# A change to a kernel

A Trainium2 kernel in raw Bass. Each change is traced through the code before it is run; then its result is given, and at the end why.

## The inputs

From the reference program:

~~~python
kernel_name = 'mk_adaln_attn_ffn_d2_seqx_r8_b4e510'
~~~

The reference program's inputs, by name, type and shape:

~~~text
x: float32 [4, 256, 256]
fside_BxSxS_0: float32 [4, 256, 256]
cond_512: float32 [4, 64]
L0_cond_w: float32 [256]
L0_cond_u: float32 [256]
L0_attn_Wq: float32 [256, 256]
L0_attn_bq: float32 [256]
L0_attn_Wk: float32 [256, 256]
L0_attn_bk: float32 [256]
L0_attn_Wv: float32 [256, 256]
L0_attn_bv: float32 [256]
L0_attn_Wo: float32 [256, 256]
L0_attn_bo: float32 [256]
L0_cond2_w: float32 [256]
L0_cond2_u: float32 [256]
L0_ffn_weight: bfloat16 [256, 256]
L1_cond_w: float32 [256]
L1_cond_u: float32 [256]
L1_attn_w_project: float32 [768, 256]
L1_attn_w_out: float32 [256, 256]
L1_cond2_w: float32 [256]
L1_cond2_u: float32 [256]
L1_ffn_wg_router: float32 [32, 256]
L1_ffn_w_gate: float32 [32, 256, 176]
L1_ffn_w_up: float32 [32, 256, 176]
L1_ffn_w_down: float32 [32, 176, 256]
L1_ffn_ws_gate: float32 [256, 352]
L1_ffn_ws_up: float32 [256, 352]
L1_ffn_ws_down: float32 [352, 256]
~~~

## The kernel

This version passes the check below. Parts that the changes do not touch are left out, as marked.

~~~python
from contextlib import ExitStack
import concourse.bass as bass
from concourse import mybir
P = 128
F32 = mybir.dt.float32
F32R = mybir.dt.float32r
BF16 = mybir.dt.bfloat16
I32 = mybir.dt.int32
U32 = mybir.dt.uint32
ACT = mybir.ActivationFunctionType
ALU = mybir.AluOpType
AX = mybir.AxisListType
B, T, C, TD = 4, 256, 256, 64
TOK = B * T
NC = C // P
NT = TOK // P
HEADS, HD = 16, 16
SLOT = 32
HPT = P // SLOT
QUADS = HEADS // HPT
PAIRS = HEADS // 2
RING = 4
LAG = 3
CONDS = 4
HI, LO = 0, 1
PRODUCTS = ((HI, HI), (HI, LO), (LO, HI))
E, TOPK, F, FS = 32, 6, 176, 352
CAP = 2 * (TOK * TOPK // E)
CT = CAP // P
GT = T // P
GROUPS = NT // GT
ROWS = E * CAP
GU = 3 * P
FR = F - P
FH = P // 2
FST = -(-FS // P)
RINGE = 4
LEFT = C
WEIGHTS = C + 1
RW = C + 1 + E
E4M3_MAX = 448.0
V_W, V_U = 0, CONDS * NC
V_BQ, V_BK = 2 * CONDS * NC, 2 * CONDS * NC + NC
V_BO, V_BV = V_BK + NC, V_BK + 2 * NC
V_MASK = V_BV + NC
V_N = V_MASK + 2
def build(nc, A, out):
    ctx = ExitStack()
    with ctx:
        def sb(name, shape, dt=F32):
            return ctx.enter_context(nc.sbuf_tensor(name, shape, dt))
        def ps(name, shape, dt=F32):
            return ctx.enter_context(nc.psum_tensor(name, shape, dt))
        sems = {}
        def sem(name):
            if name not in sems:
                sems[name] = ctx.enter_context(nc.semaphore(name))
            return sems[name]
        x = sb("x", [P, NC, TOK])
        side = sb("side", [P, NC, TOK])
        c_all = sb("c_all", [P, NC, TOK])
# ... lines 62 to 78 left out
        last = sb("last", [P, 2, NC])
# ... lines 80 to 88 left out
        S = ps("S", [P, HPT, 512])
        TB = ps("TB", [P, 2, 512])
        PJ = ps("PJ", [P, 512])
        OB = ps("OB", [P, 512])
# ... lines 93 to 100 left out
        x8m = sb("x8m", [P, NC, TOK])
# ... lines 102 to 123 left out
        mask = sb("mask", [P, NT, E])
        y_weight = sb("y_weight", [P, RINGE, CT])
        y_token = sb("y_token", [P, RINGE, CT], U32)
        sg = sb("sg", [P, 2, 512])
        early = ExitStack()
        def sb_early(name, shape, dt=F32):
            return early.enter_context(nc.sbuf_tensor(name, shape, dt))
# ... lines 131 to 134 left out
        both = sb_early("both", [P, 2, NC, T])
        nd = sb_early("nd", [P, 2, NC, T])
        rden = sb_early("rden", [P, 2, NC, T])
        wq = [sb_early(f"wq{l}", [P, NC, C]) for l in range(2)]
        wk = [sb_early(f"wk{l}", [P, NC, C]) for l in range(2)]
        wv = [sb_early(f"wv{l}", [P, NC, C]) for l in range(2)]
        wo = [sb_early(f"wo{l}", [P, NC, C]) for l in range(2)]
        early.close()
        wgu_s = sb("wgu_s", [P, 2, 2, NC, GU])
        wd_s = sb("wd_s", [P, 2, 2, 2, C])
        xgT = sb("xgT", [P, 2, 2, NC, CAP])
        hidden_s = sb("hidden_s", [P, 2, 2, 2, CAP])
        x_tok = sb("x_tok", [P, NT, RW])
        def over(t, lo, *shape):
            names = "abcd"[:len(t.shape) - 1]
            flat = t[tuple([slice(None)] * len(t.shape))].rearrange(f"p {' '.join(names)} -> p ({' '.join(names)})")
            n = 1
            for d in shape:
                n *= d
            names = "abcd"[:len(shape)]
            return flat[:, lo:lo + n].rearrange(f"p ({' '.join(names)}) -> p {' '.join(names)}",
                                                **dict(zip(names, shape)))
        w8f = over(c_all, 0, NC, C)
        w8m = over(c_all, NC * C, NC, C)
        chosen = over(prob, 0, NT, TOPK, E)
        base = over(side, 0, NT, C)
        hs = over(probT, 0, FST, 512)
        xg = over(ratio, 0, RINGE, CT, RW)
        wgu = over(ratio, RINGE * CT * RW, RINGE, NC, GU)
        wd = over(x8m, 0, RINGE, 2, C)
        sil = over(ek, 3072, 2, CAP)
        hidden_f = over(c_all, 0, 2, CAP)
        ye_sb = over(sig, 0, 2, CT, C)
        xe_rows = nc.dram_tensor("xe_rows", [ROWS, RW], F32).ap()
        block = ctx.enter_context(nc.Block())
        SPL = T // P
        HALVES = ((0, slice(0, P)), (1, slice(P, 3 * P)))
        def ratios_of(L, b, last):
            n = 1 + 2 * b + L * (2 * B)
            if L == 0:
                return ((1, b, n, 1), (2, 0, n + 1, 0)) if last else ((0, b + 1, n, 1), (1, b, n + 1, 0))
            return ((3, b, n, 1),) if last else ((2, b + 1, n, 1), (3, b, n + 1, 0))
        AT = (dict(key=0, den=1, forward=2, backward=2, refine=3, done=3, bonus=1, num=2, inverse=2),
              dict(key=4, den=5, forward=6, backward=6, refine=7, done=7, bonus=5, num=6, inverse=6))
        RESIDUAL_AT = 2
        SCORING, PLACING = 13, 6
        def settle(eng, who):
            eng.sem_inc(sem(f"settled_{who}"), 1)
        def fast(ap):
            return ap.bitcast(F32R)
        def tok(b):
            return bass.ds(b * T, T)
        @block.sync
        def _(eng):
            eng.dma_start(vec[:, :], A["vec"]).then_inc(sem("vec_in"), 16)
            eng.dma_start(cond[:, :, :], A["cond"].rearrange("(o b) t -> o b t", o=1).broadcast_to([P, B, TD])).then_inc(sem("cond_in"), 16)
            eng.dma_start(x[:, :, :], A["x"]).then_inc(sem("x_in"), 16)
            eng.dma_start(side[:, :, 0:T], A["side"][:, :, 0:T]).then_inc(sem("side_in"), 16)
            eng.dma_start(side[:, :, T:], A["side"][:, :, T:]).then_inc(sem("side_rest_in"), 16)
            eng.dma_start(w8raw[:, :, :], A["w8"]).then_inc(sem("w8_in"), 16)
            eng.dma_start(ident[:, :], A["ident"]).then_inc(sem("const_in"), 16)
            eng.dma_start(ident_b[:, :], A["ident_b"]).then_inc(sem("const_in"), 16)
            eng.dma_start(causal_b[:, :], A["causal"]).then_inc(sem("const_in"), 16)
            for l in range(2):
                for n, w in (("wq", wq), ("wk", wk), ("wv", wv), ("wo", wo)):
                    eng.dma_start(w[l][:, :, :], A[f"{n}{l}"]).then_inc(sem(f"w{l}_in"), 16)
            for n, t in (("w_router", w_router), ("ws_gu", ws_gu), ("ws_d", ws_d), ("tri", tri_b), ("ones", ones_b),
                         ("expert_of", expert_of), ("left", left)):
                eng.dma_start(t[tuple([slice(None)] * len(t.shape))], A[n]).then_inc(sem("moe_in"), 16)
            eng.wait_ge(sem("zeros_made"), 1)
            n = 4
            flat = xe_rows.rearrange("(n p r) c -> n p r c", n=n, p=P)
            for i in range(n):
                eng.dma_start(flat[i], x8m[:, 0:1, 0:RW].broadcast_to([P, ROWS // (n * P), RW]))\
                   .then_inc(sem("slots_zeroed"), 16)
            def load_weights(e, j, first):
                if not first:
                    eng.wait_ge(sem("wgu_low"), e - RINGE + 1)
                eng.dma_start(wgu[:, j, :, :], A["wgu"][bass.ds(e, 1)].rearrange("e p k n -> (e p) k n"))\
                   .then_inc(sem(f"wgu_in{j}"), 16)
                if not first:
                    eng.wait_ge(sem("wd_low"), e - RINGE + 1)
                eng.dma_start(wd[:, j, :, :], A["wd"][bass.ds(e, 1)].rearrange("e p k n -> (e p) k n"))\
                   .then_inc(sem(f"wd_in{j}"), 16)
            def load_rows(e, j, first):
                if not first:
                    eng.wait_ge(sem("y_to"), 2 * (e - RINGE + 1))
                    eng.wait_ge(sem("x_turned"), NC * (e - RINGE + 1))
                eng.dma_start(xg[:, j, :, :], xe_rows[bass.ds(e * CAP, CAP), :].rearrange("(t p) c -> p t c", p=P))\
                   .then_inc(sem(f"xg_in{j}"), 16)
            eng.wait_ge(sem("c3_made"), B)
            for j in range(RINGE):
                load_weights(j, j, True)
            eng.wait_ge(sem("scattered"), 16 * NT * TOPK)
            for j in range(RINGE):
                load_rows(j, j, True)
            for t in range(NT):
                eng.wait_ge(sem("base_made"), t + 1)
                eng.dma_start(out[t * P:(t + 1) * P, :], base[:, t, :]).then_inc(sem("base_stored"), 16)
            with eng.Fori(0, E // RINGE - 1, 1) as g:
                for j in range(RINGE):
                    load_rows((g + 1) * RINGE + j, j, False)
                    load_weights((g + 1) * RINGE + j, j, False)
            eng.wait_ge(sem("added"), 16 * CT * E)
        @block.gpsimd
        def _(eng):
            eng.memset(v_sb[:, :, :, :], 0.0).then_inc(sem("v_zeroed"), 1)
            eng.memset(x8m[:, 0, :], 0.0).then_inc(sem("zeros_made"), 1)
            def bonus(b, n, buf):
                eng.wait_ge(sem("bonus_exp"), n + 1)
                settle(eng, "pool")
                eng.tensor_tensor(eu[:, buf, 1, :, :], eu[:, buf, 0, :, :], side[:, :, tok(b)], ALU.mult)\
                   .then_inc(sem("bonus_made"), 1)
            def numerator(n, buf):
                eng.wait_ge(sem("bonus_made"), n + 1)
                if not (isinstance(n, int) and n == 0):
                    eng.wait_ge(sem("ratio_made"), n)
                eng.wait_ge(sem("backward"), 2 * n + 2)
                settle(eng, "pool")
                eng.tensor_tensor(nd[:, 1, :, :], both[:, 1, :, :], eu[:, buf, 1, :, :], ALU.add)\
                   .then_inc(sem("num_made"), 1)
            def normalise(L, v, j):
                eng.wait_ge(sem(f"rtotal_{L}"), v + 1)
                settle(eng, "pool")
                for h in range(2):
                    for st, cols in HALVES:
                        p = prob[:, j % RING, h, cols]
                        ins = eng.tensor_scalar(p, p, rtotal[:, j % RING, st, h:h + 1], 1.0, ALU.mult, ALU.mult)
                ins.then_inc(sem(f"normal_{L}"), 1)
# ... lines 264 to 269 left out
            def attention(L):
                for v in range(LAG - 1):
                    normalise(L, v, v)
                def batch(b, last):
                    for j in range(PAIRS):
                        if j < PAIRS - LAG + 1 or not last:
                            normalise(L, b * PAIRS + j + LAG - 1, j + LAG - 1)
                        for r, (i, bb, n, buf) in enumerate(ratios_of(L, b, last)):
                            if j == AT[r]["bonus"]:
                                bonus(bb, n, buf)
                            if j == AT[r]["num"]:
                                numerator(n, buf)
                with eng.Fori(0, B - 1, 1) as b:
                    batch(b, False)
                batch(B - 1, True)
# ... lines 285 to 288 left out
            for b in range(B):
                eng.wait_ge(sem("y8_made"), b + 1)
                eng.tensor_tensor(x[:, :, tok(b)], x[:, :, tok(b)], y8[:, :, tok(b)], ALU.add).then_inc(sem("x_res_8"), 1)
            attention(1)
            eng.wait_ge(sem("slots_zeroed"), 64)
            for t in range(NT):
                eng.wait_ge(sem("weights_made"), t // GT + 1)
                eng.wait_ge(sem("slots_made"), t // GT + 1)
                eng.wait_ge(sem("x_tok_made"), t + 1)
                for k in range(TOPK):
                    eng.indirect_dma_start(xe_rows, bass.IndirectOffsetOnAxis(slot_i[:, t, k:k + 1], 0),
                                           x_tok[:, t, :], None, bounds_check=ROWS - 1, oob_is_err=False)\
                       .then_inc(sem("scattered"), 16)
            def low(e, j):
                eng.wait_ge(sem("w_hi"), 2 * e + 1)
                settle(eng, "pool")
                eng.tensor_tensor(fast(wgu_s[:, j % 2, LO, :, :]), wgu[:, j, :, :], wgu_s[:, j % 2, HI, :, :], ALU.subtract)\
                   .then_inc(sem("wgu_low"), 1)
            def add(e, j):
                eng.wait_ge(sem("y_out"), e + 1)
                if not (isinstance(e, int) and e == 0):
                    eng.wait_ge(sem("added"), 16 * CT * e)
                settle(eng, "pool")
                for t in range(CT):
                    eng.indirect_dma_start(out, bass.IndirectOffsetOnAxis(y_token[:, j, t:t + 1], 0),
                                           ye_sb[:, j % 2, t, :], None, bounds_check=TOK - 1, oob_is_err=False,
                                           compute_op=ALU.add).then_inc(sem("added"), 16)
            low(0, 0)
            low(1, 1)
            low(2, 2)
            eng.wait_ge(sem("base_stored"), 16 * NT)
            def group(g, last):
                for j in range(RINGE):
                    e = g * RINGE + j
                    if not (last and j >= RINGE - 3):
                        low(e + 3, (j + 3) % RINGE)
                    add(e, j)
            group(0, False)
            with eng.Fori(1, E // RINGE - 1, 1) as g:
                group(g, False)
            group(E // RINGE - 1, True)
        @block.scalar
        def _(eng):
            eng.wait_ge(sem("tf_sum"), 1)
            eng.activation(tf[:, :], tf[:, :], ACT.Sigmoid).then_inc(sem("tf_made"), 1)
            eng.wait_ge(sem("x_in"), 16)
            eng.activation(sig[:, :, :], x[:, :, :], ACT.Sigmoid).then_inc(sem("sig_made"), 1)
            eng.preload_act_table_set("natural_log_exp_and_others")
            eng.wait_ge(sem("vec_in"), 16)
            eng.activation(ew[:, :], vec[:, V_W:V_W + CONDS * NC], ACT.Exp).then_inc(sem("ew_made"), 1)
# ... lines 339 to 342 left out
            def bonus_exp(n, buf):
                eng.wait_ge(sem("bonus_arg"), n + 1)
                eng.activation(eu[:, buf, 0, :, :], eu[:, buf, 1, :, :], ACT.Exp).then_inc(sem("bonus_exp"), 1)
            def inverse(n):
                eng.wait_ge(sem("den_capped"), n + 1)
                eng.activation(rden[:, 1, :, :], rden[:, 0, :, :], ACT.Ln).then_inc(sem("den_ln"), 1)
                eng.wait_ge(sem("den_ln"), n + 1)
                eng.activation(rden[:, 1, :, :], rden[:, 1, :, :], ACT.Exp, scale=-1.0).then_inc(sem("den_inv"), 1)
# ... lines 351 to 364 left out
            def turned_out(L, v, j):
                eng.wait_ge(sem(f"turned_{L}"), v + 1)
                eng.activation(probT[:, j % 2, :, :], TB[:, :, 0:3 * P], ACT.Copy).then_inc(sem(f"turned_out_{L}"), 1)
            def o_out(L, b, c, first):
                eng.wait_ge(sem(f"pv_{L}"), b * PAIRS + 4 * c + 4)
                if c == 0 and not first:
                    eng.wait_ge(sem(f"y_mm_{L}"), b)
                bias = vec[:, V_BV + c:V_BV + c + 1] if L == 0 else 0.0
                eng.activation(o_sb[:, c, :], OB[:, 0:T], ACT.Identity, bias=bias)\
                   .then_inc(sem(f"o_out_{L}"), 1)
            def k_out(L, b, first):
                eng.wait_ge(sem(f"k_mm_{L}"), b + 1)
                if not first:
                    eng.wait_ge(sem(f"score_{L}"), b * PAIRS)
                for c in range(NC):
                    bias = vec[:, V_BK + c:V_BK + c + 1] if L == 0 else 0.0
                    ins = eng.activation(k_sb[:, c, :], PJ[:, c * T:(c + 1) * T], ACT.Identity, bias=bias)
                ins.then_inc(sem(f"k_out_{L}"), 1)
            def v_out(L, b):
                eng.wait_ge(sem(f"v_mm_{L}"), b + 1)
                eng.wait_ge(sem("v_zeroed"), 1)
                for par in range(2):
                    ins = eng.activation(v_sb[:, :, par::2, par * HD:(par + 1) * HD],
                                         PJ[:, :].rearrange("p (t h d) -> p t h d", t=SPL, h=HEADS)[:, :, par::2, :],
                                         ACT.Copy)
                ins.then_inc(sem(f"v_out_{L}"), 1)
            def sigmoid_x(L, b):
                eng.wait_ge(sem(f"x_res_{L}"), b + 1)
                eng.activation(sig[:, :, tok(b)], x[:, :, tok(b)], ACT.Sigmoid).then_inc(sem(f"sig_{L}"), 1)
# ... lines 394 to 427 left out
            for b in range(B):
                eng.activation(c_all[:, :, tok(b)], c_all[:, :, tok(b)], ACT.Copy, scale=inv8[:, 0:1])\
                   .then_inc(sem("x8_scaled"), 1)
            eng.wait_ge(sem("scale_ab"), 1)
            for b in range(B + 1):
                if b < B:
                    eng.wait_ge(sem("lin8_mm"), b + 1)
                    eng.activation(y8[:, :, tok(b)], S[:, b, :].rearrange("p (c t) -> p c t", c=NC), ACT.Copy,
                                   scale=scale_ab[:, 0:1]).then_inc(sem("y8_made"), 1)
                if b:
# ... lines 438 to 441 left out
            for q in range(GROUPS):
                tiles = slice(q * GT, (q + 1) * GT)
                eng.wait_ge(sem("logit_made"), q + 1)
                eng.activation(score[:, tiles, :], logit[:, tiles, :], ACT.Exp).then_inc(sem("score_exp"), 1)
                for t in range(q * GT, (q + 1) * GT):
                    eng.wait_ge(sem("x_tok_mm"), t + 1)
                    eng.activation(x_tok[:, t, 0:C], TB[:, t % 2, 0:C], ACT.Copy).then_inc(sem("x_tok_made"), 1)
            for n in range(TOK // 512 * FST):
                rows = slice(0, min(P, FS - n % FST * P))
                eng.wait_ge(sem("shared_mm"), n + 1)
                if n >= 2:
                    eng.wait_ge(sem("shared_h"), n - 1)
                eng.activation(sg[rows, n % 2, :], S[rows, n % 2 * 2, :], ACT.Silu).then_inc(sem("shared_silu"), 1)
                if n % FST == FST - 1:
                    for t in range(n // FST * 4, n // FST * 4 + 4):
                        eng.wait_ge(sem("base_mm"), t + 1)
                        eng.activation(base[:, t, :], TB[:, t % 2, 0:C], ACT.Copy).then_inc(sem("base_made"), 1)
            def silu(e, j, first):
                eng.wait_ge(sem("gu_mm"), e + 1)
                if not (first and j < 2):
                    eng.wait_ge(sem("h_made"), 2 * (e - 1))
                eng.activation(sil[:, j % 2, :], S[:, 0, 0:CAP], ACT.Silu).then_inc(sem("silu_made"), 1)
                eng.activation(sg[FH:, j % 2, 0:CAP], S[0:FH, 2, 0:CAP], ACT.Silu).then_inc(sem("silu_made"), 1)
            def rows_high(e, j):
                for k in range(NC):
                    eng.wait_ge(sem("x_turned"), NC * e + k + 1)
                    eng.activation(fast(xgT[:, j % 2, HI, k, :]), TB[:, k, 0:CAP], ACT.Copy).then_inc(sem("x_hi"), 1)
            def hidden_high(e, j):
                eng.wait_ge(sem("h_made"), 2 * e + 1)
                eng.activation(fast(hidden_s[:, j % 2, HI, 0, :]), hidden_f[:, 0, :], ACT.Copy).then_inc(sem("h_hi"), 1)
                eng.wait_ge(sem("h_made"), 2 * e + 2)
                eng.activation(fast(hidden_s[0:FH, j % 2, HI, 1, :]), hidden_f[FH:, 1, :], ACT.Copy)
                eng.activation(fast(hidden_s[FH:, j % 2, LO, 1, :]), hidden_f[FH:, 1, :], ACT.Copy)\
                   .then_inc(sem("h_hi"), 1)
            def y_out(e, j):
                eng.wait_ge(sem("down_mm"), e + 1)
                eng.wait_ge(sem("y_to"), 2 * e + 2)
                if not (isinstance(e, int) and e < 2):
                    eng.wait_ge(sem("added"), 16 * CT * (e - 1))
                for t in range(CT):
                    src = PJ[:, t * C:(t + 1) * C] if t < 2 else OB[:, 0:C]
                    ins = eng.activation(ye_sb[:, j % 2, t, :], src, ACT.Copy, scale=y_weight[:, j, t:t + 1])
                ins.then_inc(sem("y_out"), 1)
            rows_high(0, 0)
            def group(g, first, last):
                for j in range(RINGE):
                    e = g * RINGE + j
                    if not (last and j == RINGE - 1):
                        rows_high(e + 1, j + 1)
                    silu(e, j, first)
                    hidden_high(e, j)
                    if not (first and j == 0):
                        y_out(e - 1, (j - 1) % RINGE)
            group(0, True, False)
            with eng.Fori(1, E // RINGE - 1, 1) as g:
                group(g, False, False)
            group(E // RINGE - 1, False, True)
            y_out(E - 1, RINGE - 1)
        @block.tensor
        def _(eng):
            def project(dst, w, n_out):
                for c in range(NC):
                    for k in range(NC):
                        ins = eng.matmul(dst[:, c * T:(c + 1) * T], w[:, k, c * P:(c + 1) * P], cst[:, k, :],
                                         start=k == 0, stop=k == NC - 1)
                ins.then_inc(sem(n_out), 1)
            def q_mm(L, b, first):
# ... lines 509 to 512 left out
                elif L:
                    eng.wait_ge(sem("c_ready_1"), 1)
                else:
                    eng.wait_ge(sem("ratio_made"), 1)
                if not first:
                    eng.wait_ge(sem(f"v_out_{L}"), b)
                    if not (isinstance(b, int) and b == 1):
                        eng.wait_ge(sem(f"x_res_{L}"), b - 1)
                project(PJ, wq[L], f"q_mm_{L}")
            def k_mm(L, b):
                eng.wait_ge(sem(f"q_out_{L}"), b + 1)
                project(PJ, wk[L], f"k_mm_{L}")
            def v_mm(L, b, t):
                if t == 0:
                    eng.wait_ge(sem(f"k_out_{L}"), b + 1)
                for k in range(NC):
                    ins = eng.matmul(PJ[:, t * C:(t + 1) * C], cst[:, k, t * P:(t + 1) * P], wv[L][:, k, :],
                                     start=k == 0, stop=k == NC - 1)
                if t == SPL - 1:
                    ins.then_inc(sem(f"v_mm_{L}"), 1)
# ... lines 533 to 558 left out
            def turn(L, v, j, first):
                eng.wait_ge(sem(f"normal_{L}"), v + 1)
                if not first:
                    eng.wait_ge(sem(f"turned_out_{L}"), v)
                for h in range(2):
                    for f in range(3):
                        ins = eng.transpose(TB[:, h, f * P:(f + 1) * P], prob[:, j % RING, h, f * P:(f + 1) * P],
                                            ident[:, :])
                ins.then_inc(sem(f"turned_{L}"), 1)
# ... lines 568 to 700 left out
            def turn_rows(e, j, g, first):
                eng.wait_ge(sem(f"xg_in{j % RINGE}"), 16 * (g + 1))
                for k in range(NC):
                    if first:
                        eng.wait_ge(sem("base_made"), NT)
                    else:
                        eng.wait_ge(sem("x_lo"), NC * (e - 1) + k + 1)
                    for t in range(CT):
                        ins = eng.transpose(TB[:, k, t * P:(t + 1) * P], xg[:, j % RINGE, t, k * P:(k + 1) * P],
                                            ident[:, :])
                    ins.then_inc(sem("x_turned"), 1)
            def gate_up(e, j, first):
                eng.wait_ge(sem("wgu_low"), e + 1)
                eng.wait_ge(sem("x_lo"), NC * (e + 1))
                if not first:
                    eng.wait_ge(sem("h_made"), 2 * e)
                else:
                    eng.wait_ge(sem("shared_h"), 2 * FST)
                for m in range(3):
                    n = 0
                    for k in range(NC):
                        for a, b in PRODUCTS:
                            ins = eng.matmul(S[:, m, 0:CAP], fast(wgu_s[:, j % 2, a, k, m * P:(m + 1) * P]),
                                             fast(xgT[:, j % 2, b, k, :]), start=n == 0, stop=n == NC * len(PRODUCTS) - 1)
                            n += 1
                ins.then_inc(sem("gu_mm"), 1)
            def down(e, j, first):
                eng.wait_ge(sem("wd_low"), e + 1)
                eng.wait_ge(sem("h_lo"), 2 * e + 2)
                if not first:
                    eng.wait_ge(sem("y_out"), e)
                for t in range(CT):
                    dst = PJ[:, t * C:(t + 1) * C] if t < 2 else OB[:, 0:C]
                    for n, (a, b) in enumerate(PRODUCTS):
                        eng.matmul(dst, fast(hidden_s[:, j % 2, a, 0, t * P:(t + 1) * P]), fast(wd_s[:, j % 2, b, 0, :]),
                                   start=n == 0, stop=False)
                    for b, rows in ((HI, slice(0, P)), (LO, slice(0, FH))):
                        ins = eng.matmul(dst, fast(hidden_s[rows, j % 2, HI, 1, t * P:(t + 1) * P]),
                                         fast(wd_s[rows, j % 2, b, 1, :]), start=False, stop=b == LO)
                ins.then_inc(sem("down_mm"), 1)
            turn_rows(0, 0, 0, True)
            def group(g, first, last):
                for j in range(RINGE):
                    e = g * RINGE + j
                    if not (last and j == RINGE - 1):
                        turn_rows(e + 1, j + 1, g + (j + 1) // RINGE, False)
                    gate_up(e, j, first and j == 0)
                    if not (first and j == 0):
                        down(e - 1, (j - 1) % RINGE, first and j == 1)
            group(0, True, False)
            with eng.Fori(1, E // RINGE - 1, 1) as g:
                group(g, False, False)
            group(E // RINGE - 1, False, True)
            down(E - 1, RINGE - 1, False)
        @block.vector
        def _(eng):
            eng.wait_ge(sem("cond_in"), 16)
            eng.tensor_reduce(tf[:, :], cond[:, :, :], AX.X, ALU.add).then_inc(sem("tf_sum"), 1)
            eng.wait_ge(sem("side_in"), 16)
            eng.wait_ge(sem("vec_in"), 16)
            eng.tensor_scalar(ek[:, 1, :, 0:T], side[:, :, 0:T], 30.0, None, ALU.min).then_inc(sem("k_capped"), 1)
            eng.wait_ge(sem("tf_made"), 1)
            eng.tensor_scalar(half_tf[:, :], tf[:, :], 0.5, 0.5, ALU.mult, ALU.add).then_inc(sem("tf_parts"), 1)
            eng.tensor_scalar(neg_out_tf[:, :], tf[:, :], -0.2, -0.8, ALU.mult, ALU.add).then_inc(sem("tf_parts"), 1)
            eng.wait_ge(sem("dw_made"), 1)
            eng.wait_ge(sem("tf_parts"), 2)
# ... lines 767 to 769 left out
            eng.wait_ge(sem("decay_made"), 1)
            eng.tensor_scalar(decay_p[:, :, :], decay[:, :, :], 1.0, None, ALU.add).then_inc(sem("decay_parts"), 1)
            eng.tensor_scalar(decay_m[:, :, :], decay[:, :, :], -1.0, 1.0, ALU.mult, ALU.add).then_inc(sem("decay_parts"), 1)
            eng.wait_ge(sem("decay_parts"), 2)
            eng.tensor_tensor(decay_q[:, :, :], decay_p[:, :, :], decay_m[:, :, :], ALU.mult).then_inc(sem("decay_q"), 1)
            def bonus_arg(i, b, n, buf):
                if not (isinstance(n, int) and n < 2):
                    eng.wait_ge(sem("num_made"), n - 1)
                for c in range(NC):
                    ins = eng.tensor_scalar(eu[:, buf, 1, c, :], side[:, c, tok(b)],
                                            vec[:, V_U + i * NC + c:V_U + i * NC + c + 1], 30.0, ALU.add, ALU.min)
                ins.then_inc(sem("bonus_arg"), 1)
            def scan_forward(i, b, n, kv):
                for c in range(NC):
                    d = decay[:, i * NC + c, bass.ds(b, 1)].broadcast_to([P, T])
                    ins = eng.tensor_tensor_scan(fwd[:, kv, c, :], d, ek[:, kv, c, tok(b)], 0.0, ALU.mult, ALU.add)
                ins.then_inc(sem("forward"), 1)
                eng.wait_ge(sem("forward"), 2 * n + kv + 1)
# ... lines 788 to 803 left out
            def denominator(n, buf):
                eng.wait_ge(sem("backward"), 2 * n + 1)
                eng.wait_ge(sem("bonus_exp"), n + 1)
                eng.tensor_tensor(nd[:, 0, :, :], both[:, 0, :, :], eu[:, buf, 0, :, :], ALU.add)\
                   .then_inc(sem("den_made"), 1)
                eng.wait_ge(sem("den_made"), n + 1)
                eng.tensor_scalar(rden[:, 0, :, :], nd[:, 0, :, :], 1e-8, None, ALU.max).then_inc(sem("den_capped"), 1)
            def refine(n):
                eng.wait_ge(sem("den_inv"), n + 1)
                eng.tensor_tensor(nd[:, 0, :, :], rden[:, 0, :, :], rden[:, 1, :, :], ALU.mult).then_inc(sem("newton"), 1)
                eng.wait_ge(sem("newton"), 2 * n + 1)
                eng.scalar_tensor_tensor(rden[:, 0, :, :], nd[:, 0, :, :], 2.0, rden[:, 1, :, :], ALU.subtract, ALU.mult)\
                   .then_inc(sem("newton"), 1)
            def make_ratio(i, b, n):
                eng.wait_ge(sem("newton"), 2 * n + 2)
                eng.wait_ge(sem("num_made"), n + 1)
                eng.tensor_tensor(ratio[:, i, :, tok(b)], rden[:, 0, :, :], nd[:, 1, :, :], ALU.mult)\
                   .then_inc(sem("ratio_made"), 1)
            def gate(b, n, sigmoid, nsig):
                eng.wait_ge(sem(sigmoid), nsig)
                eng.wait_ge(sem("newton"), 2 * n + 2)
                eng.scalar_tensor_tensor(rden[:, 1, :, :], sig[:, :, tok(b)], neg_out_tf[:, bass.ds(b, 1)],
                                         rden[:, 0, :, :], ALU.mult, ALU.mult).then_inc(sem("gated"), 1)
            def next_input(L, b, n, ngate):
                eng.wait_ge(sem("gated"), ngate)
                eng.wait_ge(sem("num_made"), n + 1)
                if not (isinstance(b, int) and b == 0):
                    eng.wait_ge(sem(f"v_mm_{L}"), b)
                eng.tensor_tensor(cst[:, :, :], rden[:, 1, :, :], nd[:, 1, :, :], ALU.mult)\
                   .then_inc(sem("ratio_made"), 1)
            def apply(dst, i, b, done, sigmoid, nsig, nratio):
                eng.wait_ge(sem(sigmoid), nsig)
                eng.wait_ge(sem("ratio_made"), nratio)
                eng.scalar_tensor_tensor(dst, sig[:, :, tok(b)], neg_out_tf[:, bass.ds(b, 1)],
                                         ratio[:, i, :, tok(b)], ALU.mult, ALU.mult).then_inc(sem(done), 1)
# ... lines 839 to 859 left out
            def condition(L, b):
                apply(c_all[:, :, tok(b)], 1 + 2 * L, b, ("c8_made", "c3_made")[L], f"sig_{L}", b + 1, 2 * B * (L + 1))
                if L == 0:
                    eng.wait_ge(sem("c8_made"), b + 1)
                    eng.tensor_reduce(amax_x[:, 0, b:b + 1], c_all[:, :, tok(b)], AX.XY, ALU.max,
                                      apply_absolute_value=True).then_inc(sem("amax_x"), 1)
# ... lines 866 to 875 left out
            def maxima(L, v, j):
                eng.wait_ge(sem(f"score_{L}"), v + 1)
                for st, cols in HALVES:
                    ins = eng.tensor_reduce(negmax[:, j % RING, st, :], S[:, 2 * (j % 2):2 * (j % 2) + 2, cols],
                                            AX.X, ALU.max, negate=True)
                ins.then_inc(sem(f"max_{L}"), 1)
            def totals(L, v, j):
                eng.wait_ge(sem(f"exp_{L}"), v + 1)
                eng.reciprocal(rtotal[:, j % RING, :, :], total[:, j % RING, :, :]).then_inc(sem(f"rtotal_{L}"), 1)
            def residual(L, b):
                eng.wait_ge(sem(f"y_mm_{L}"), b + 1)
                for c in range(NC):
                    bias = vec[:, V_BO + c:V_BO + c + 1] if L == 0 else 0.0
                    ins = eng.scalar_tensor_tensor(x[:, c, tok(b)], PJ[:, c * T:(c + 1) * T], bias,
                                                   x[:, c, tok(b)], ALU.add, ALU.add)
                ins.then_inc(sem(f"x_res_{L}"), 1)
            def quantise(dst, v, m, name, count):
                eng.tensor_scalar(m.bitcast(I32), v.bitcast(I32), 0x7F800000, None, ALU.bitwise_and)\
                   .then_inc(sem(name), 1)
                eng.wait_ge(sem(name), count + 1)
                eng.tensor_scalar(m, m, 2.0 ** -6, 1.5 * 2.0 ** 20, ALU.max, ALU.mult).then_inc(sem(name), 1)
                eng.wait_ge(sem(name), count + 2)
                eng.tensor_tensor(v, v, m, ALU.add).then_inc(sem(name), 1)
                eng.wait_ge(sem(name), count + 3)
                eng.tensor_tensor(dst, v, m, ALU.subtract).then_inc(sem(name + "_done"), 1)
            def scale_of(j, gsem):
                eng.wait_ge(sem(gsem), 1)
                eng.tensor_scalar(scale8[:, j:j + 1], gmax[:, j:j + 1], 1.0 / E4M3_MAX, 1e-12, ALU.mult, ALU.max)\
                   .then_inc(sem("scale8"), 1)
                eng.wait_ge(sem("scale8"), 2 - j)
                eng.reciprocal(inv8[:, j:j + 1], scale8[:, j:j + 1]).then_inc(sem("inv8"), 1)
                eng.wait_ge(sem("inv8"), 2 - j)
            def quantise_weight():
                scale_of(1, "gmax_w")
                eng.tensor_scalar(w8f[:, :, :], w8raw[:, :, :], inv8[:, 1:2], None, ALU.mult).then_inc(sem("w8q"), 1)
                eng.wait_ge(sem("w8q"), 1)
                quantise(w8[:, :, :], w8f[:, :, :], w8m[:, :, :], "w8q", 1)
# ... lines 913 to 973 left out
            def along(v, n):
                return v.rearrange("p (t o) -> p t o", o=1).broadcast_to([P, GT, n])
            def choose(q):
# ... lines 977 to 983 left out
                eng.wait_ge(sem("score_exp"), q + 1)
                eng.tensor_reduce(score_sum[:, 0, g], score[:, g, :], AX.X, ALU.add).then_inc(sem("scoring"), 1)
                eng.wait_ge(sem("scoring"), at + 2)
                eng.reciprocal(score_sum[:, 1, g], score_sum[:, 0, g]).then_inc(sem("scoring"), 1)
# ... lines 988 to 1011 left out
                eng.tensor_copy(mask_b[:, g, :], mask[:, g, :]).then_inc(sem("mask_made"), 1)
                eng.tensor_reduce(w_sum[:, 0, g], top_w[:, g, 0:TOPK], AX.X, ALU.add).then_inc(sem("scoring"), 1)
                eng.wait_ge(sem("scoring"), at + 10)
                eng.tensor_scalar(w_sum[:, 1, g], w_sum[:, 0, g], 1e-20, None, ALU.add).then_inc(sem("scoring"), 1)
                eng.wait_ge(sem("scoring"), at + 11)
                eng.reciprocal(w_sum[:, 0, g], w_sum[:, 1, g]).then_inc(sem("scoring"), 1)
# ... lines 1018 to 1024 left out
            def place_group(q):
                g, at = slice(q * GT, (q + 1) * GT), PLACING * q
                eng.wait_ge(sem("place_mm"), q + 1)
                for t in range(q * GT, (q + 1) * GT):
# ... lines 1029 to 1032 left out
                eng.wait_ge(sem("placing"), at + 1)
                eng.tensor_reduce(place[:, g, :], chosen[:, g, :, :], AX.X, ALU.add).then_inc(sem("placing"), 1)
                eng.wait_ge(sem("placing"), at + 2)
                eng.tensor_scalar(valid[:, g, :], place[:, g, :], float(CAP), None, ALU.is_lt).then_inc(sem("placing"), 1)
                eng.wait_ge(sem("placing"), at + 3)
                eng.tensor_tensor(slot[:, 0, g, :], place[:, g, :], valid[:, g, :], ALU.mult).then_inc(sem("placing"), 1)
                eng.tensor_scalar(slot[:, 2, g, :], valid[:, g, :], -float(ROWS), float(ROWS), ALU.mult, ALU.add)\
                   .then_inc(sem("placing"), 1)
                eng.wait_ge(sem("placing"), at + 5)
                eng.scalar_tensor_tensor(slot[:, 1, g, :], top_ef[:, g, 0:TOPK], float(CAP), slot[:, 0, g, :],
                                         ALU.mult, ALU.add).then_inc(sem("placing"), 1)
                eng.wait_ge(sem("placing"), at + PLACING)
                eng.tensor_tensor(slot_i[:, g, :], slot[:, 1, g, :], slot[:, 2, g, :], ALU.add)\
                   .then_inc(sem("slots_made"), 1)
            choose(0)
            for q in range(1, GROUPS):
                choose(q)
                place_group(q - 1)
            place_group(GROUPS - 1)
            for n in range(TOK // 512 * FST):
                rows = slice(0, min(P, FS - n % FST * P))
                eng.wait_ge(sem("shared_silu"), n + 1)
                if n >= FST:
                    eng.wait_ge(sem("base_mm"), 4)
                eng.tensor_tensor(hs[rows, n % FST, :], sg[rows, n % 2, :], S[rows, n % 2 * 2 + 1, :], ALU.mult)\
                   .then_inc(sem("shared_h"), 1)
            def weights_high(e, j, g, part):
                eng.wait_ge(sem(f"{('wgu_in', 'wd_in')[part]}{j}"), 16 * (g + 1))
                if not (isinstance(e, int) and e < 2):
                    eng.wait_ge(sem(("gu_mm", "down_mm")[part]), e - 1)
                hi, w = ((wgu_s[:, j % 2, HI, :, :], wgu[:, j, :, :]), (wd_s[:, j % 2, HI, :, :], wd[:, j, :, :]))[part]
                eng.tensor_copy(fast(hi), w).then_inc(sem("w_hi"), 1)
            def down_low(e, j):
                eng.wait_ge(sem("w_hi"), 2 * e + 2)
                eng.tensor_tensor(fast(wd_s[:, j % 2, LO, :, :]), wd[:, j, :, :], wd_s[:, j % 2, HI, :, :], ALU.subtract)\
                   .then_inc(sem("wd_low"), 1)
            def send_to(e, j, g):
                eng.wait_ge(sem(f"xg_in{j}"), 16 * (g + 1))
                if not (isinstance(e, int) and e < RINGE):
                    eng.wait_ge(sem("added"), 16 * CT * (e - RINGE + 1))
                eng.tensor_scalar(y_token[:, j, :], xg[:, j, :, LEFT], -1.0, float(TOK), ALU.mult, ALU.add)\
                   .then_inc(sem("y_to"), 1)
                eng.tensor_copy(y_weight[:, j, :].rearrange("p (t o) -> p t o", o=1), xg[:, j, :, bass.ds(e + WEIGHTS, 1)])\
                   .then_inc(sem("y_to"), 1)
            def rows_low(e, j):
                for k in range(NC):
                    eng.wait_ge(sem("x_hi"), NC * e + k + 1)
                    eng.tensor_tensor(fast(xgT[:, j % 2, LO, k, :]), TB[:, k, 0:CAP], xgT[:, j % 2, HI, k, :], ALU.subtract)\
                       .then_inc(sem("x_lo"), 1)
            def hidden(e, j):
                if not (isinstance(e, int) and e == 0):
                    eng.wait_ge(sem("h_lo"), 2 * e)
                eng.wait_ge(sem("silu_made"), 2 * e + 1)
                eng.tensor_tensor(hidden_f[:, 0, :], sil[:, j % 2, :], S[:, 1, 0:CAP], ALU.mult)\
                   .then_inc(sem("h_made"), 1)
                eng.wait_ge(sem("silu_made"), 2 * e + 2)
                eng.tensor_tensor(hidden_f[FH:, 1, :], sg[FH:, j % 2, 0:CAP], S[FH:, 2, 0:CAP],
                                  ALU.mult).then_inc(sem("h_made"), 1)
            def hidden_low(e, j):
                eng.wait_ge(sem("h_hi"), 2 * e + 1)
                eng.tensor_tensor(fast(hidden_s[:, j % 2, LO, 0, :]), hidden_f[:, 0, :],
                                  hidden_s[:, j % 2, HI, 0, :], ALU.subtract).then_inc(sem("h_lo"), 1)
                eng.wait_ge(sem("h_hi"), 2 * e + 2)
                eng.tensor_tensor(fast(hidden_s[FH:, j % 2, HI, 1, :]), hidden_f[FH:, 1, :],
                                  hidden_s[FH:, j % 2, LO, 1, :], ALU.subtract).then_inc(sem("h_lo"), 1)
            weights_high(0, 0, 0, 0)
            weights_high(0, 0, 0, 1)
            down_low(0, 0)
            send_to(0, 0, 0)
            rows_low(0, 0)
            def group(g, first, last):
                for j in range(RINGE):
                    e = g * RINGE + j
                    final = last and j == RINGE - 1
                    if not final:
                        weights_high(e + 1, (j + 1) % RINGE, g + (j + 1) // RINGE, 0)
                        rows_low(e + 1, j + 1)
                    hidden(e, j)
                    if not final:
                        weights_high(e + 1, (j + 1) % RINGE, g + (j + 1) // RINGE, 1)
                        down_low(e + 1, (j + 1) % RINGE)
                    hidden_low(e, j)
                    if not final:
                        send_to(e + 1, (j + 1) % RINGE, g + (j + 1) // RINGE)
            group(0, True, False)
            with eng.Fori(1, E // RINGE - 1, 1) as g:
                group(g, False, False)
            group(E // RINGE - 1, False, True)
def layout(inputs):
    import numpy as np
    def chunks(w, n=NC):
        return np.ascontiguousarray(w.reshape(n, P, -1).transpose(1, 0, 2))
# ... lines 1125 to 1128 left out
    vec = np.zeros((P, V_N), np.float32)
    for i, n in enumerate(("L0_cond", "L0_cond2", "L1_cond", "L1_cond2")):
        vec[:, V_W + i * NC:V_W + (i + 1) * NC] = f32[n + "_w"].reshape(NC, P).T
        vec[:, V_U + i * NC:V_U + (i + 1) * NC] = f32[n + "_u"].reshape(NC, P).T
# ... lines 1133 to 1140 left out
    proj = f32["L1_attn_w_project"]
    for l, (q, k, v, o) in enumerate(((f32["L0_attn_Wq"], f32["L0_attn_Wk"], f32["L0_attn_Wv"], f32["L0_attn_Wo"]),
                                      (proj[:C], proj[C:2 * C], proj[2 * C:], f32["L1_attn_w_out"]))):
        a[f"wq{l}"], a[f"wk{l}"], a[f"wv{l}"] = chunks(q.T), chunks(k.T), chunks(v.T)
# ... lines 1145 to 1150 left out
    a["ws_d"] = chunks(wsd, FST)
    wgu = np.zeros((E, C, GU), np.float32)
    gate, up = f32["L1_ffn_w_gate"], f32["L1_ffn_w_up"]
    wgu[:, :, :P], wgu[:, :, P:2 * P] = gate[:, :, :P], up[:, :, :P]
    wgu[:, :, 2 * P:2 * P + FR], wgu[:, :, 2 * P + 64:2 * P + 64 + FR] = gate[:, :, P:], up[:, :, P:]
    a["wgu"] = np.ascontiguousarray(wgu.reshape(E, NC, P, GU).transpose(0, 2, 1, 3))
    wd = np.zeros((E, P, 2, C), np.float32)
# ... lines 1158 to 1163 left out
    a["expert_of"] = np.tile(np.arange(E, dtype=np.float32), (P, 1))
    return a
def kernel(**inputs):
# ... lines 1167 to 1171 left out
    args = {n[3:]: nc.dram_tensor(n, v.shape, mybir.dt.from_np(v.dtype), kind="ExternalInput").ap()
            for n, v in arrays.items()}
    out = nc.dram_tensor("out_0", (TOK, C), F32, kind="ExternalOutput").ap()
# ... lines 1175 to 1178 left out
~~~

## The check

Each version is built for the chip and then run in the instruction-level simulator with its race detector on. The run must end, and the outputs must be finite and agree with the reference within bounds. A version can fail by a data race, a semaphore race, a deadlock, NaN or inf, wrong values, a read of memory that it has not written, or a refusal by the build. The simulator fills memory that was never written with NaN and refuses most reads of bytes that still belong to an earlier tile.

## Change 1, to the kernel above

~~~diff
--- before.py
+++ after.py
@@ -141,9 +141,8 @@
         wo = [sb_early(f"wo{l}", [P, NC, C]) for l in range(2)]
         early.close()
         wgu_s = sb("wgu_s", [P, 2, 2, NC, GU])
-        wd_s = sb("wd_s", [P, 2, 2, 2, C])
         xgT = sb("xgT", [P, 2, 2, NC, CAP])
-        hidden_s = sb("hidden_s", [P, 2, 2, 2, CAP])
+        hidden_f = sb("hidden_f", [P, 2, 2, CAP])
         x_tok = sb("x_tok", [P, NT, RW])
         def over(t, lo, *shape):
             names = "abcd"[:len(t.shape) - 1]
@@ -163,7 +162,6 @@
         wgu = over(ratio, RINGE * CT * RW, RINGE, NC, GU)
         wd = over(x8m, 0, RINGE, 2, C)
         sil = over(ek, 3072, 2, CAP)
-        hidden_f = over(c_all, 0, 2, CAP)
         ye_sb = over(sig, 0, 2, CT, C)
         xe_rows = nc.dram_tensor("xe_rows", [ROWS, RW], F32).ap()
         block = ctx.enter_context(nc.Block())
@@ -213,7 +211,7 @@
                 eng.dma_start(wgu[:, j, :, :], A["wgu"][bass.ds(e, 1)].rearrange("e p k n -> (e p) k n"))\
                    .then_inc(sem(f"wgu_in{j}"), 16)
                 if not first:
-                    eng.wait_ge(sem("wd_low"), e - RINGE + 1)
+                    eng.wait_ge(sem("down_mm"), e - RINGE + 1)
                 eng.dma_start(wd[:, j, :, :], A["wd"][bass.ds(e, 1)].rearrange("e p k n -> (e p) k n"))\
                    .then_inc(sem(f"wd_in{j}"), 16)
             def load_rows(e, j, first):
@@ -299,34 +297,20 @@
                     eng.indirect_dma_start(xe_rows, bass.IndirectOffsetOnAxis(slot_i[:, t, k:k + 1], 0),
                                            x_tok[:, t, :], None, bounds_check=ROWS - 1, oob_is_err=False)\
                        .then_inc(sem("scattered"), 16)
-            def low(e, j):
-                eng.wait_ge(sem("w_hi"), 2 * e + 1)
-                settle(eng, "pool")
-                eng.tensor_tensor(fast(wgu_s[:, j % 2, LO, :, :]), wgu[:, j, :, :], wgu_s[:, j % 2, HI, :, :], ALU.subtract)\
-                   .then_inc(sem("wgu_low"), 1)
             def add(e, j):
                 eng.wait_ge(sem("y_out"), e + 1)
-                if not (isinstance(e, int) and e == 0):
-                    eng.wait_ge(sem("added"), 16 * CT * e)
+                eng.wait_ge(sem("added"), 16 * CT * e)
                 settle(eng, "pool")
                 for t in range(CT):
                     eng.indirect_dma_start(out, bass.IndirectOffsetOnAxis(y_token[:, j, t:t + 1], 0),
                                            ye_sb[:, j % 2, t, :], None, bounds_check=TOK - 1, oob_is_err=False,
                                            compute_op=ALU.add).then_inc(sem("added"), 16)
-            low(0, 0)
-            low(1, 1)
-            low(2, 2)
             eng.wait_ge(sem("base_stored"), 16 * NT)
-            def group(g, last):
+            def group(g):
                 for j in range(RINGE):
-                    e = g * RINGE + j
-                    if not (last and j >= RINGE - 3):
-                        low(e + 3, (j + 3) % RINGE)
-                    add(e, j)
-            group(0, False)
-            with eng.Fori(1, E // RINGE - 1, 1) as g:
-                group(g, False)
-            group(E // RINGE - 1, True)
+                    add(g * RINGE + j, j)
+            with eng.Fori(0, E // RINGE, 1) as g:
+                group(g)
         @block.scalar
         def _(eng):
             eng.wait_ge(sem("tf_sum"), 1)
@@ -466,13 +450,6 @@
                 for k in range(NC):
                     eng.wait_ge(sem("x_turned"), NC * e + k + 1)
                     eng.activation(fast(xgT[:, j % 2, HI, k, :]), TB[:, k, 0:CAP], ACT.Copy).then_inc(sem("x_hi"), 1)
-            def hidden_high(e, j):
-                eng.wait_ge(sem("h_made"), 2 * e + 1)
-                eng.activation(fast(hidden_s[:, j % 2, HI, 0, :]), hidden_f[:, 0, :], ACT.Copy).then_inc(sem("h_hi"), 1)
-                eng.wait_ge(sem("h_made"), 2 * e + 2)
-                eng.activation(fast(hidden_s[0:FH, j % 2, HI, 1, :]), hidden_f[FH:, 1, :], ACT.Copy)
-                eng.activation(fast(hidden_s[FH:, j % 2, LO, 1, :]), hidden_f[FH:, 1, :], ACT.Copy)\
-                   .then_inc(sem("h_hi"), 1)
             def y_out(e, j):
                 eng.wait_ge(sem("down_mm"), e + 1)
                 eng.wait_ge(sem("y_to"), 2 * e + 2)
@@ -489,7 +466,6 @@
                     if not (last and j == RINGE - 1):
                         rows_high(e + 1, j + 1)
                     silu(e, j, first)
-                    hidden_high(e, j)
                     if not (first and j == 0):
                         y_out(e - 1, (j - 1) % RINGE)
             group(0, True, False)
@@ -724,19 +700,16 @@
                                              fast(xgT[:, j % 2, b, k, :]), start=n == 0, stop=n == NC * len(PRODUCTS) - 1)
                             n += 1
                 ins.then_inc(sem("gu_mm"), 1)
-            def down(e, j, first):
-                eng.wait_ge(sem("wd_low"), e + 1)
-                eng.wait_ge(sem("h_lo"), 2 * e + 2)
+            def down(e, j, g, first):
+                eng.wait_ge(sem(f"wd_in{j}"), 16 * (g + 1))
+                eng.wait_ge(sem("h_made"), 2 * e + 2)
                 if not first:
                     eng.wait_ge(sem("y_out"), e)
                 for t in range(CT):
                     dst = PJ[:, t * C:(t + 1) * C] if t < 2 else OB[:, 0:C]
-                    for n, (a, b) in enumerate(PRODUCTS):
-                        eng.matmul(dst, fast(hidden_s[:, j % 2, a, 0, t * P:(t + 1) * P]), fast(wd_s[:, j % 2, b, 0, :]),
-                                   start=n == 0, stop=False)
-                    for b, rows in ((HI, slice(0, P)), (LO, slice(0, FH))):
-                        ins = eng.matmul(dst, fast(hidden_s[rows, j % 2, HI, 1, t * P:(t + 1) * P]),
-                                         fast(wd_s[rows, j % 2, b, 1, :]), start=False, stop=b == LO)
+                    for part in range(2):
+                        ins = eng.matmul(dst, hidden_f[:, j % 2, part, t * P:(t + 1) * P], wd[:, j % RINGE, part, :],
+                                         start=part == 0, stop=part == 1)
                 ins.then_inc(sem("down_mm"), 1)
             turn_rows(0, 0, 0, True)
             def group(g, first, last):
@@ -746,12 +719,12 @@
                         turn_rows(e + 1, j + 1, g + (j + 1) // RINGE, False)
                     gate_up(e, j, first and j == 0)
                     if not (first and j == 0):
-                        down(e - 1, (j - 1) % RINGE, first and j == 1)
+                        down(e - 1, (j - 1) % RINGE, g if j else g - 1, first and j == 1)
             group(0, True, False)
             with eng.Fori(1, E // RINGE - 1, 1) as g:
                 group(g, False, False)
             group(E // RINGE - 1, False, True)
-            down(E - 1, RINGE - 1, False)
+            down(E - 1, RINGE - 1, E // RINGE - 1, False)
         @block.vector
         def _(eng):
             eng.wait_ge(sem("cond_in"), 16)
@@ -1056,16 +1029,14 @@
                     eng.wait_ge(sem("base_mm"), 4)
                 eng.tensor_tensor(hs[rows, n % FST, :], sg[rows, n % 2, :], S[rows, n % 2 * 2 + 1, :], ALU.mult)\
                    .then_inc(sem("shared_h"), 1)
-            def weights_high(e, j, g, part):
-                eng.wait_ge(sem(f"{('wgu_in', 'wd_in')[part]}{j}"), 16 * (g + 1))
+            def weights_split(e, j, g):
+                eng.wait_ge(sem(f"wgu_in{j}"), 16 * (g + 1))
                 if not (isinstance(e, int) and e < 2):
-                    eng.wait_ge(sem(("gu_mm", "down_mm")[part]), e - 1)
-                hi, w = ((wgu_s[:, j % 2, HI, :, :], wgu[:, j, :, :]), (wd_s[:, j % 2, HI, :, :], wd[:, j, :, :]))[part]
-                eng.tensor_copy(fast(hi), w).then_inc(sem("w_hi"), 1)
-            def down_low(e, j):
-                eng.wait_ge(sem("w_hi"), 2 * e + 2)
-                eng.tensor_tensor(fast(wd_s[:, j % 2, LO, :, :]), wd[:, j, :, :], wd_s[:, j % 2, HI, :, :], ALU.subtract)\
-                   .then_inc(sem("wd_low"), 1)
+                    eng.wait_ge(sem("gu_mm"), e - 1)
+                eng.tensor_copy(fast(wgu_s[:, j % 2, HI, :, :]), wgu[:, j, :, :]).then_inc(sem("w_hi"), 1)
+                eng.wait_ge(sem("w_hi"), e + 1)
+                eng.tensor_tensor(fast(wgu_s[:, j % 2, LO, :, :]), wgu[:, j, :, :], wgu_s[:, j % 2, HI, :, :],
+                                  ALU.subtract).then_inc(sem("wgu_low"), 1)
             def send_to(e, j, g):
                 eng.wait_ge(sem(f"xg_in{j}"), 16 * (g + 1))
                 if not (isinstance(e, int) and e < RINGE):
@@ -1080,24 +1051,19 @@
                     eng.tensor_tensor(fast(xgT[:, j % 2, LO, k, :]), TB[:, k, 0:CAP], xgT[:, j % 2, HI, k, :], ALU.subtract)\
                        .then_inc(sem("x_lo"), 1)
             def hidden(e, j):
-                if not (isinstance(e, int) and e == 0):
-                    eng.wait_ge(sem("h_lo"), 2 * e)
+                if not (isinstance(e, int) and e < 2):
+                    eng.wait_ge(sem("down_mm"), e - 1)
                 eng.wait_ge(sem("silu_made"), 2 * e + 1)
-                eng.tensor_tensor(hidden_f[:, 0, :], sil[:, j % 2, :], S[:, 1, 0:CAP], ALU.mult)\
+                eng.tensor_tensor(hidden_f[:, j % 2, 0, :], sil[:, j % 2, :], S[:, 1, 0:CAP], ALU.mult)\
                    .then_inc(sem("h_made"), 1)
                 eng.wait_ge(sem("silu_made"), 2 * e + 2)
-                eng.tensor_tensor(hidden_f[FH:, 1, :], sg[FH:, j % 2, 0:CAP], S[FH:, 2, 0:CAP],
+                eng.tensor_tensor(hidden_f[FH:, j % 2, 1, :], sg[FH:, j % 2, 0:CAP], S[FH:, 2, 0:CAP],
                                   ALU.mult).then_inc(sem("h_made"), 1)
-            def hidden_low(e, j):
-                eng.wait_ge(sem("h_hi"), 2 * e + 1)
-                eng.tensor_tensor(fast(hidden_s[:, j % 2, LO, 0, :]), hidden_f[:, 0, :],
-                                  hidden_s[:, j % 2, HI, 0, :], ALU.subtract).then_inc(sem("h_lo"), 1)
-                eng.wait_ge(sem("h_hi"), 2 * e + 2)
-                eng.tensor_tensor(fast(hidden_s[FH:, j % 2, HI, 1, :]), hidden_f[FH:, 1, :],
-                                  hidden_s[FH:, j % 2, LO, 1, :], ALU.subtract).then_inc(sem("h_lo"), 1)
-            weights_high(0, 0, 0, 0)
-            weights_high(0, 0, 0, 1)
-            down_low(0, 0)
+            for j in range(2):
+                eng.memset(hidden_f[0:FH, j, 1, :], 0.0).then_inc(sem("h_padded"), 1)
+            eng.wait_ge(sem("h_padded"), 2)
+            weights_split(0, 0, 0)
+            weights_split(1, 1, 0)
             send_to(0, 0, 0)
             rows_low(0, 0)
             def group(g, first, last):
@@ -1105,13 +1071,10 @@
                     e = g * RINGE + j
                     final = last and j == RINGE - 1
                     if not final:
-                        weights_high(e + 1, (j + 1) % RINGE, g + (j + 1) // RINGE, 0)
                         rows_low(e + 1, j + 1)
                     hidden(e, j)
-                    if not final:
-                        weights_high(e + 1, (j + 1) % RINGE, g + (j + 1) // RINGE, 1)
-                        down_low(e + 1, (j + 1) % RINGE)
-                    hidden_low(e, j)
+                    if not (last and j >= RINGE - 2):
+                        weights_split(e + 2, (j + 2) % RINGE, g + (j + 2) // RINGE)
                     if not final:
                         send_to(e + 1, (j + 1) % RINGE, g + (j + 1) // RINGE)
             group(0, True, False)
~~~

### Trace

1. The diff, hunk by hunk.
 - Allocation: `wd_s`, `hidden_s` and the view `hidden_f` over `c_all` go. A real `hidden_f [P,2,2,CAP]` comes after `xgT`, which moves `x_tok`.
 - Sync: the refill of `wd` waits on `down_mm` instead of `wd_low`.
 - Pool: `low` goes; `add` runs in one Fori from 0 and always waits on `added`.
 - Scalar: `hidden_high` and `h_hi` go.
 - Tensor: `down` waits on `wd_in{j}` and `h_made`, and does two plain fp32 matmuls per t from `hidden_f` and `wd`. It takes a new argument g.
 - Vector: `weights_split` does both halves of `wgu_s`, two experts ahead. `hidden` writes slot j % 2 after a `down_mm` wait. Two memsets carry `h_padded`. `down_low` and `hidden_low` go.

2. Space and shapes. CAP = 2*(1024*6//32) = 384 and CT = 3. Per partition, `wd_s` freed 8192 B and `hidden_s` 12288 B, while `hidden_f` takes 2*2*384*4 = 6144 B. The total falls by 14336 B at most.

3. Aliasing after `early.close()`. From the region's start, `wgu_s` takes 0..12288, `xgT` ..24576, `hidden_f` ..30720 and `x_tok` (8*289*4 = 9248 B) ..39968. `x_tok` formerly began at 45056. The listed early tensors sum to 28672 B plus four unprinted lines, so `x_tok` may now lie over attention weights such as `wo1`. Can it be written while they are still read? Scalar's `x_tok[:, t, 0:C]` copy stands after its attention work and waits on `x_tok_mm`. Vector's choose follows its residuals, and `residual(1,3)` waits for `y_mm_1` = 4, after which no projection reads a weight. The lines writing the LEFT and weight columns are partly left out and are not guessed at. No printed write conflicts. The `hidden_f` memset comes after choose on vector, behind the same waits.

4. Does part 1 of the down product still have the right numbers? Old code put the high half of `hidden_f[FH:,1]` in rows 0..63 and the low half in rows 64..127, and multiplied all 128 rows with `wd_s[..., HI, 1, :]`. The low half in rows 64..127 only makes sense if `wd` repeats its 48 tail rows there, as `wgu` layout repeats blocks at 2P and 2P+64. The layout lines for `wd` are left out. The new code multiplies rows 64..127 by that repeat and rows 0..63 by zero, giving the product once.

5. Are rows 0..63 of part 1 finite and zero? `eng.memset(hidden_f[0:FH, j, 1, :], 0.0)` runs for j = 0, 1 with a wait for `h_padded` ≥ 2 before any `hidden`. `h_made` increments follow it, and `down` waits on those. `hidden` writes only `FH:` of part 1, so the zeros persist for all 32 experts. Rows 112..127 hold silu(0)*0 = 0.

6. Operand legality. Both matmul operands are plain fp32 SBUF, as in `project`; K = 128, M = 128, N = 256. t = 0 and t = 1 share bank PJ, each group closed before the next starts; clearing bits leaves the first group's finished data, as the Trainium skill's page on PSUM says. `hidden` starts its inputs and output at partition 64 alike.

7. `hidden_f` reuse. `hidden(e)` waits `down_mm` ≥ e-1, so `down(e-2)` has completed, the last reader of slot e % 2. For e = 2 that is `down_mm` ≥ 1; for e = 31, ≥ 30. `down(e)` waits `h_made` ≥ 2e+2, both halves written.

8. `wd` ring. `down(e-1)` at j = 0 gets g-1: for g = 1, expert 3, `wd_in3` ≥ 16; for g = 7, expert 27, `wd_in3` ≥ 112, the seventh load. Final `down(31)` waits 128. Could a later load fill the count? The refill for e waits `down_mm` ≥ e-3, which is `down(e-4)` complete, so one load per slot is in flight. This agrees with the Trainium skill's DMA page on one semaphore per slot. The initial loads still follow `c3_made`.

9. `wgu_s` split. `weights_split(e)` waits `wgu_in{j}` at 16*(g+1), then `gu_mm` ≥ e-1, so `gate_up(e-2)` has finished with the slot. `w_hi` now counts one per expert: e = 0 waits 1, e = 5 waits 6. This wait covers the same-engine read of HI. Group 0 splits 2, 3, 4 (j 0, g+1 = 1), 5; group 7 splits 30 and 31 and skips the rest: 32 in all. Refill of `wgu` waits `wgu_low` ≥ e-3, after both reads.

10. Is there a cycle? Vector trip e: `rows_low(e+1)`, `hidden(e)`, split(e+2), `send_to(e+1)`. Split(4) at e = 2 needs sync's rows(4) (`y_to` ≥ 2, `x_turned` ≥ 2) and `wgu_low` ≥ 1, all met. Split(5) at e = 3 comes behind the `wd` load of 4, needing `down(0)`, which tensor does in trip 1. In general split(e+2) sits behind `down_mm` ≥ e-2, i.e. `down(e-3)`, issued in tensor trip e-2. `hidden(e)` needs `down(e-2)`, issued in trip e-1 before `gate_up(e)`. `down(e-1)` needs `y_out(e-2)`, from scalar trip e-1. Everything points backward.

11. Scalar without `hidden_high`. `silu(e)` still waits `h_made` ≥ 2(e-1) before reusing `sil` and `sg` slot j % 2. `gate_up(e)` waits `h_made` ≥ 2e before overwriting S, so no bank is read and written together. `y_out` gates the PJ and OB banks. First `down(0)` follows `h_made` 2, later than all residual reads of PJ.

12. Pool. With g = 0, j = 0 the wait is `added` ≥ 0, met at once. Trip e waits 48e, all of the previous adds, so `added` has one possible filling set; `base_stored` is still awaited first. Does anyone still await `low`? `wgu_low` is raised by vector instead, and the printed waiters see the same counts.

13. Weighing. Every changed count closes and the cycle test is clean. The riskiest new access is tensor's direct read of `wd`, closed by `eng.wait_ge(sem("down_mm"), e - RINGE + 1)` on the refill and `wd_in{j}` on the read. Residual doubt lies in the unprinted `x_tok` column writes at its new address and in the repeated `wd` rows. The forecast is a pass.

Verdict before the run: it passes the check (chance of passing: 86 in 100).

### Result

The version passed the check.

## Why change 1 passed

A near version failed with a data race:

~~~text
RaceCondition: Single-core race (core 0)
READ(x8m) without proper synchronization with prior op WRITE(x8m) that updates wd_in3 to 128, but this READ only waited on wd_in3 >= 112. The prior op is SDMA packets on HWDGE queue of SP (qSPDynamicHW) engines 0,1,2,3,4,5,6,7,8,9,10,11,12,13,14,15 (#131 on engine 0).
Prior Instruction I-223 :  SP DMACopy out=[dt.float32@x8m_set+1536:[[2048, 128], [1, 512]], R64[SP_bcreg0_lo:SP_bcreg0_hi]] in=[dt.float32@in_wd_set:R[SP_tmp_221][[512, 128], [1, 512]], R64[SP_bcreg0_lo:SP_bcreg0_hi]] queue=qSPDynamicHW mode=Copy oob_is_err=True cce_op=AluOpType.bypass single_packet=False ant_dge_precooked=True  update:S[wd_in3]+=16
[cut]
~~~

From that version to this one:

~~~diff
--- before.py
+++ after.py
@@ -701,5 +701,6 @@
                             n += 1
                 ins.then_inc(sem("gu_mm"), 1)
-            def down(e, j, first):
+            def down(e, j, g, first):
+                eng.wait_ge(sem(f"wd_in{j}"), 16 * (g + 1))
                 eng.wait_ge(sem("h_made"), 2 * e + 2)
                 if not first:
@@ -719,10 +720,10 @@
                     gate_up(e, j, first and j == 0)
                     if not (first and j == 0):
-                        down(e - 1, (j - 1) % RINGE, first and j == 1)
+                        down(e - 1, (j - 1) % RINGE, g if j else g - 1, first and j == 1)
             group(0, True, False)
             with eng.Fori(1, E // RINGE - 1, 1) as g:
                 group(g, False, False)
             group(E // RINGE - 1, False, True)
-            down(E - 1, RINGE - 1, False)
+            down(E - 1, RINGE - 1, E // RINGE - 1, False)
         @block.vector
         def _(eng):
~~~

The easiest place to break is the operand that changed readers. Formerly vector waited on `wd_in{j}` and copied `wd` into `wd_s`, and tensor waited on `wd_low`. Now tensor reads `wd[:, j % RINGE, part, :]` itself. `h_made` covers `hidden_f`; the line that covers every load of `wd`, the last one included, is `eng.wait_ge(sem(f"wd_in{j}"), 16 * (g + 1))`. The refill is held by `eng.wait_ge(sem("down_mm"), e - RINGE + 1)`.

The near version lacks the first wait. Its message names a write at `x8m_set+1536`; a slot of `wd` is 2 * 256 = 512 elements, so this is slot 3. The value 128 = 16 * 8 is that slot's eighth load, expert 31. The reader is not named; it is likely a matmul of `down(E - 1, RINGE - 1, False)`. In this version `g` = 7 makes it wait for 128.

The 112 is likely indirect. `gate_up(e)` precedes `down(e - 1)` and depends on a `wgu` load that SP issued after expert e - 1's `wd` load. The Trainium skill's DMA page says the increment is strongly ordered after earlier writes of the same SDMA engine. Nothing is loaded after expert 31's `wd`.

The deciding rule, from the code, the message and that page: a reader of DMA data must be ordered behind that load's full count, or behind the full count of a later load on the same queue and the same SDMA engines.

The trace in hindsight. The forecast was right. Step 8 decided it: it checked the new tensor wait at 16, 112 and 128 and tied the refill to `down_mm`; step 13 named this as the riskiest access. The near run confirms that the last wait, 128, is needed. One statement in step 4 is false: the `wgu` layout does not repeat a block at 2P and 2P+64. It puts the gate tail, `gate[:, :, P:]`, at 2P and the up tail, `up[:, :, P:]`, at 2P+64. The other steps hold.

Step 4 inferred repeated `wd` rows, whose layout lines are left out. The old use of rows 64..127 supports that inference, the `wgu` layout does not, and the agreeing values settle it for this input. Step 3 left open the unprinted writes of the `x_tok` columns at the new address; the clean race check settles that for the simulated run. Nothing was run on a chip.

To carry over. When a change removes a staging copy so that another engine reads a DMA buffer directly, check that the new reader takes over the load's wait with the right count up to the last load, and that the refill waits for the new reader.
